# A change to a kernel

A Trainium2 kernel in Tile for eight cores. Each change is traced through the code before it is run; then its result is given, and at the end why.

## The inputs

From the reference program:

~~~python
kernel_name = 'mk_early_fusion_d1_tok_img256_r4_ef3f9c'
~~~

The reference program's inputs, by name, type and shape, before any split over the cores:

~~~text
x: bfloat16 [64, 64, 64, 1]
txt: bfloat16 [64, 32, 64]
L0_tok_p_w: bfloat16 [32, 3]
L0_tok_p_b: bfloat16 [32]
L0_tok_fw: bfloat16 [4, 2, 32, 32, 12, 12, 2]
L0_tok_w1_w: bfloat16 [4, 32, 32]
L0_tok_w1_b: bfloat16 [4, 32]
L0_tok_w2_w: bfloat16 [4, 32, 32]
L0_tok_w2_b: bfloat16 [4, 32]
L0_tok_q1_w: bfloat16 [4, 32]
L0_tok_q1_b: bfloat16 [4]
L0_tok_q2_w: bfloat16 [1, 4]
L0_tok_q2_b: bfloat16 [1]
L0_ffn_Wg: bfloat16 [64, 8]
L0_ffn_bg: bfloat16 [8]
L0_ffn_bias: bfloat16 [8]
L0_ffn_W1: bfloat16 [8, 64, 128]
L0_ffn_b1: bfloat16 [8, 128]
L0_ffn_W2: bfloat16 [8, 128, 64]
L0_ffn_b2: bfloat16 [8, 64]
~~~

## The kernel

This version passes the check below.

~~~python
import numpy as np
import ml_dtypes
from concourse import mybir, bass
import concourse.tile as tile
BF = mybir.dt.bfloat16
F32 = mybir.dt.float32
F16 = mybir.dt.float16
ACTF = mybir.ActivationFunctionType
ALU = mybir.AluOpType
AX = mybir.AxisListType
SH = ("core_a", "core_b", "hbm")
GROUPS = [list(range(8))]
def input_shard_spec():
    return {"x": (SH, None, None, None), "txt": (SH, None, None)}
def _consts():
    bf = ml_dtypes.bfloat16
    f = {}
    n = np.arange(64)
    kx = np.concatenate([np.arange(12), np.arange(52, 64)])
    ky = np.arange(12)
    phx = 2 * np.pi * np.outer(kx, n) / 64
    phy = 2 * np.pi * np.outer(ky, n) / 64
    cx, sx = np.cos(phx) / 8, np.sin(phx) / 8
    cy, sy = np.cos(phy) / 8, np.sin(phy) / 8
    E = np.zeros((4, 32, 2, 2, 64))
    E[:, :24, 0, 0], E[:, :24, 0, 1] = cx, sx
    E[:, :24, 1, 0], E[:, :24, 1, 1] = -sx, cx
    perm = [(r % 4) * 6 + r // 4 for r in range(24)] + list(range(24, 32))
    f["E"] = E[:, perm].reshape(128, 256)
    w = np.where(ky == 0, 1.0, 2.0)[:, None]
    Cy = np.zeros((4, 16, 2, 2, 2, 2, 32))
    for o in range(2):
        Cy[:, :12, o, 0, :, o, :] = (w * cy).reshape(12, 2, 32)
        Cy[:, 1:12, o, 1, :, o, :] = (-2 * sy[1:]).reshape(11, 2, 32)
        Cy[:, 12, o, 0, :, o, :] = 8.0
    f["Cy"] = Cy.reshape(128, 256)
    Fy = np.zeros((2, 2, 32, 2, 12, 2))
    for o in range(2):
        Fy[:, o, :, 0, :, o] = cy.T.reshape(2, 32, 12)
        Fy[:, o, :, 1, :, o] = -sy.T.reshape(2, 32, 12)
    f["Fy"] = Fy.reshape(128, 48)
    Fx = np.zeros((2, 64, 2, 24, 2, 2))
    for b in range(2):
        Fx[b, :, 0, :, 0, b], Fx[b, :, 0, :, 1, b] = cx.T, -sx.T
        Fx[b, :, 1, :, 0, b], Fx[b, :, 1, :, 1, b] = sx.T, cx.T
    f["Fx"] = Fx.reshape(128, 192)
    F0 = np.zeros((2, 64, 2, 24))
    F0[:, :, 0], F0[:, :, 1] = cx.T, -sx.T
    f["F0"] = F0.reshape(128, 48)
    Y0 = np.zeros((2, 64, 12, 2))
    Y0[0, :, :, 0], Y0[0, :, :, 1] = cy.T, -sy.T
    Y0[1, :, :, 0], Y0[1, :, :, 1] = sy.T, cy.T
    f["Y0"] = Y0.reshape(128, 24)
    names16 = ["E", "Cy", "Fy", "Fx", "F0", "Y0"]
    c16 = np.concatenate([f[k] for k in names16], axis=1).astype(np.float16)
    off16, o = {}, 0
    for k in names16:
        off16[k] = (o, f[k].shape[1])
        o += f[k].shape[1]
    g = {}
    g["I"] = np.eye(128)
    p = np.arange(128)
    mV = np.zeros((2, 32, 2, 2, 2, 2))
    for t in range(2):
        mV[t, :, 0, 0, t, 0] = 1
        mV[t, :, 0, 1, t, 1] = 1
        mV[t, :, 1, 0, t, 1] = 1
        mV[t, :, 1, 1, t, 0] = -1
    g["mV"] = mV.reshape(128, 8)
    g["mY"] = (p[:, None] % 32 == np.arange(32)[None, :])
    mX = np.zeros((128, 2, 32))
    for yh in range(2):
        for y in range(32):
            mX[yh * 32 + y, yh, y] = 1
    g["mX"] = mX.reshape(128, 64)
    So = np.zeros((128, 16, 2, 2, 32))
    for q in range(16):
        for o2 in range(2):
            So[q * 2 + o2, q, :, o2, :] = 1
    g["So"] = So.reshape(128, 2048)
    e0 = np.zeros((128, 128))
    e0[0, 0::32] = 1
    g["e0"] = e0
    U = np.zeros((2, 64, 65))
    for d in range(63):
        U[:, d, d] = 1
        U[:, d, 63] = -1
    U[:, 63, 64] = 1
    g["U"] = U.reshape(128, 65)
    lin = np.linspace(0.0, 1.0, 64)
    GX = np.fft.rfft2(np.broadcast_to(lin[:, None], (64, 64)), norm="ortho")
    GY = np.fft.rfft2(np.broadcast_to(lin[None, :], (64, 64)), norm="ortho")
    rows = np.zeros((5, 24, 12, 2))
    for r, z in ((0, GX), (1, GY)):
        v = np.stack([z[kx][:, :12].real, z[kx][:, :12].imag], -1)
        hi = v.astype(bf).astype(np.float64)
        rows[r] = hi
        rows[r + 2] = v - hi
    rows[4, 0, 0, 0] = 64.0
    rows = rows.reshape(5, 4, 6, 3, 4, 2).transpose(0, 1, 4, 2, 3, 5).reshape(5, 576)
    gxr = np.zeros((5, 512))
    row = np.tile(lin, 8)
    hi = row.astype(bf).astype(np.float64)
    gxr[0], gxr[1] = hi, row - hi
    cg = np.concatenate([rows, gxr, np.full((5, 8), 64.0)], axis=1).astype(bf)
    cs = g.pop("So")[:32].astype(bf)
    namesb = ["I", "mV", "mY", "mX", "e0", "U"]
    cb = np.concatenate([np.asarray(g[k], np.float64) for k in namesb], axis=1).astype(bf)
    offb, o = {}, 0
    for k in namesb:
        offb[k] = (o, g[k].shape[1])
        o += g[k].shape[1]
    gy = lin.reshape(2, 32).T
    gyp = np.tile(gy, (4, 1)).astype(np.float32)
    return c16, off16, cb, offb, cg, cs, gyp
def kernel(tc, ins, outs):
    nc = tc.nc
    c16_np, off16, cb_np, offb, cg_np, cs_np, gy_np = _consts()
    c16_d = nc.inline_tensor(c16_np, name="c16")
    cb_d = nc.inline_tensor(cb_np, name="cbf")
    cg_d = nc.inline_tensor(cg_np, name="cgr")
    cs_d = nc.inline_tensor(cs_np, name="cso")
    gy_d = nc.inline_tensor(gy_np, name="cgy")
    out = outs[0]
    ins = {k: v[tuple(slice(None) for _ in v.shape)] for k, v in ins.items()}
    ET = mybir.EngineType
    from contextlib import ExitStack
    with ExitStack() as es:
        cp = es.enter_context(tc.sbuf_pool(name="cp", bufs=1))
        wp = es.enter_context(tc.sbuf_pool(name="wp", bufs=2))
        qp = es.enter_context(tc.psum_pool(name="qp", bufs=2))
        es1 = es.enter_context(ExitStack())
        gp = es1.enter_context(tc.psum_pool(name="gp", bufs=6))
        cnt = [0]
        def G(shape, dt=F32):
            cnt[0] += 1
            return gp.tile(shape, dt, name=f"g{cnt[0]}", tag="g")
        def QB():
            cnt[0] += 1
            return qp.tile([128, 512], F32, name=f"q{cnt[0]}", tag="Q")
        x_sb = cp.tile([128, 4, 64], BF, name="x_sb")
        nc.sync.dma_start(out=x_sb[:], in_=ins["x"].rearrange("(q b) x y o -> (b x) q (y o)", b=2))
        c16 = cp.tile([128, c16_np.shape[1]], F16, name="c16s")
        nc.scalar.dma_start(out=c16[:], in_=c16_d[:, :])
        warm = cp.tile([1, 1], F32, name="warm")
        nc.vector.memset(warm[:], 0.0)
        nc.scalar.activation(warm[:], warm[:], ACTF.Exp)
        cb = cp.tile([128, cb_np.shape[1]], BF, name="cbs")
        cg = cp.tile([5, cg_np.shape[1]], BF, name="cgs")
        cs = cp.tile([32, cs_np.shape[1]], BF, name="css")
        def C16(k):
            o, n = off16[k]
            return c16[:, o:o + n]
        def CB(k):
            o, n = offb[k]
            return cb[:, o:o + n]
        pw = ins["L0_tok_p_w"]
        pw0b = cp.tile([128, 32, 3], BF, name="pw0b")
        nc.sync.dma_start(out=pw0b[:].rearrange("p i c -> p (i c)"),
                          in_=pw.rearrange("i c -> (i c)").unsqueeze(0).to_broadcast([128, 96]))
        prow = cp.tile([5, 32], BF, name="prow")
        for a in range(2):
            nc.gpsimd.dma_start(out=prow[a * 2:a * 2 + 2], in_=pw[:, 1:3].rearrange("i c -> c i"))
        nc.gpsimd.dma_start(out=prow[4:5], in_=ins["L0_tok_p_b"].unsqueeze(0))
        nc.sync.dma_start(out=cg[:], in_=cg_d[:, :])
        fw = ins["L0_tok_fw"]
        wr = []
        def load_fw(l, behind=None):
            raw = wp.tile([128, 32, 72, 2], BF, name="raw", tag="raw")
            if behind is not None:
                nc.vector.tensor_copy(raw[:, 0, 0, :], behind[:, 0, 0:2])
            for h in range(2):
                for mh in range(2):
                    g0 = (h * 2 + mh) * 32
                    nc.sync.dma_start(
                        out=raw[g0:g0 + 32].rearrange("p o m c -> p o (m c)"),
                        in_=fw[l, h, :, :, mh * 6:(mh + 1) * 6].rearrange("i o x y c -> i o (x y c)"),
                    )
            return raw
        def sort_fw(l, raw):
            w = wp.tile([128, 72, 32, 2], BF, name=f"wr{l}", tag="wr")
            src = raw[:].rearrange("p o m c -> p o (m c)").bitcast(F32).rearrange("p o m -> p m o")
            dst = w[:].rearrange("p m o c -> p m (o c)").bitcast(F32)
            if l == 0:
                nc.vector.tensor_copy(dst[:, 0:38], src[:, 0:38])
                nc.scalar.copy(dst[:, 38:61], src[:, 38:61])
                nc.gpsimd.tensor_copy(dst[:, 61:72], src[:, 61:72])
            else:
                for a in range(0, 72, 12):
                    nc.gpsimd.tensor_copy(dst[:, a:a + 12], src[:, a:a + 12])
            wr.append(w)
        raw0 = load_fw(0)
        w1n = cp.tile([32, 4, 32], BF, name="w1n")
        txt_sb = cp.tile([128, 2, 64], BF, name="txt_sb")
        txt_r = ins["txt"].rearrange("b (q s) d -> (b q) (s d)", s=2)
        nc.gpsimd.dma_start(out=txt_sb[:].rearrange("p s d -> p (s d)"), in_=txt_r)
        nc.gpsimd.dma_start(out=w1n[:], in_=ins["L0_tok_w1_w"].rearrange("l o i -> o l i"))
        nc.gpsimd.dma_start(out=cb[:], in_=cb_d[:, :])
        brow = cp.tile([128, 4, 64], BF, name="brow")
        nc.vector.memset(brow[:].rearrange("p l n -> p (l n)").bitcast(F32), 0.0)
        nc.gpsimd.dma_start(out=brow[0:1, :, 0:32], in_=ins["L0_tok_w1_b"].unsqueeze(0))
        w2n = cp.tile([32, 4, 32], BF, name="w2n")
        nc.gpsimd.dma_start(out=w2n[:], in_=ins["L0_tok_w2_w"].rearrange("l o i -> o l i"))
        w2br = cp.tile([1, 4, 32], BF, name="w2br")
        nc.scalar.dma_start(out=w2br[:], in_=ins["L0_tok_w2_b"].unsqueeze(0))
        pcol = cp.tile([32, 8], BF, name="pcol")
        q1T = cp.tile([32, 4], BF, name="q1T")
        nc.scalar.dma_start(out=q1T[:], in_=ins["L0_tok_q1_w"].rearrange("m i -> i m"))
        nc.scalar.dma_start(out=pcol[:, 0:3], in_=pw[:, :])
        nc.scalar.dma_start(out=pcol[:, 3:4], in_=ins["L0_tok_p_b"].unsqueeze(1))
        P_sb, D_sb = [], []
        for h in range(2):
            p_ = cp.tile([128, 2, 3, 8, 32], BF, name=f"P_sb{h}")
            nc.vector.memset(p_[:].rearrange("p u g j k -> p (u g j k)").bitcast(F32), 0.0)
            P_sb.append(p_)
            d = cp.tile([128, 2, 16, 16, 2], BF, name=f"D_sb{h}")
            nc.gpsimd.memset(d[:].rearrange("p c q k o -> p (c q k o)").bitcast(F32), 0.0)
            D_sb.append(d)
        Xbd = [cp.tile([128, 4, 18, 4, 8], BF, name=f"Xbd{h}") for h in range(2)]
        nc.vector.memset(Xbd[0][:].rearrange("p q n g j -> p (q n g j)").bitcast(F32), 0.0)
        nc.gpsimd.memset(Xbd[1][:].rearrange("p q n g j -> p (q n g j)").bitcast(F32), 0.0)
        load = [0.0, 0.0]
        def pick(n):
            a, d = load[0] + 60 + 0.833 * n, load[1] + 75 + 1.04 * n
            if a <= d:
                load[0] = a
                return 0
            load[1] = d
            return 1
        def ev(o, i, n, relu=False):
            if pick(n) == 0:
                if relu:
                    nc.scalar.activation(o, i, ACTF.Relu)
                else:
                    nc.scalar.copy(o, i)
            elif relu:
                nc.vector.tensor_scalar(o, i, 0.0, None, op0=ALU.max)
            else:
                nc.vector.tensor_copy(o, i)
        L0w = cp.tile([128, 24, 32], BF, name="L0w")
        nc.vector.tensor_tensor(
            L0w[:], C16("Y0").unsqueeze(2).to_broadcast([128, 24, 32]),
            pw0b[:, :, 0].unsqueeze(1).to_broadcast([128, 24, 32]), op=ALU.mult)
        t0 = [G([128, 96]) for _ in range(2)]
        for bp in range(4):
            for b2 in range(2):
                for ri in range(2):
                    nc.tensor.matmul(
                        t0[b2][ri * 64:ri * 64 + 64, bp * 24:bp * 24 + 24],
                        x_sb[b2 * 64:b2 * 64 + 64, bp, :],
                        C16("F0")[b2 * 64:b2 * 64 + 64, ri * 24:ri * 24 + 24],
                        start=True, stop=True)
        T0 = cp.tile([128, 24, 4, 2], BF, name="T0")
        for b2 in range(2):
            (nc.scalar.copy if b2 else nc.vector.tensor_copy)(
                T0[:, :, :, b2], t0[b2][:].rearrange("p (q k) -> p k q", k=24))
        X_sb = [[cp.tile([128, 4, 144], BF, name=f"X_sb{i}{h}") for h in range(2)] for i in range(2)]
        hps = [G([128, 288]) for _ in range(4)]
        for q in range(4):
            for g in range(4):
                nc.tensor.matmul(
                    hps[q][g * 32:g * 32 + 32, :], prow[:, :],
                    cg[0:5, (g * 4 + q) * 36:(g * 4 + q) * 36 + 36].unsqueeze(2).to_broadcast([5, 36, 8]),
                    start=True, stop=True, tile_position=(0, g * 32))
        for q in range(4):
            for g3 in range(3):
                for c in range(2):
                    for g in range(4):
                        ky = g3 * 4 + q
                        o = hps[q][g * 32:g * 32 + 32, :].rearrange(
                            "p (k y c b) -> p k y c b", k=6, y=3, c=2)[:, :, g3, c, :]
                        nc.tensor.matmul(
                            o, L0w[:, ky * 2 + c, :],
                            T0[:, g * 6:g * 6 + 6].rearrange("p k q b -> p k (q b)"),
                            start=False, stop=True, skip_group_check=True)
        def spread(i, h):
            for g in range(4):
                o = Xbd[h][g * 32:g * 32 + 32, :, :, g].rearrange("p q n j -> p (q n) j").bitcast(F32)
                s_ = X_sb[i][h][g * 32:g * 32 + 32].rearrange("p q (n j) -> p (q n) j", j=8).bitcast(F32)
                if g % 2:
                    nc.scalar.copy(o, s_)
                    load[0] += 330
                else:
                    nc.vector.tensor_copy(o, s_)
                    load[1] += 220
        for h in range(2):
            for q in range(4):
                ev(X_sb[0][h][:, q].rearrange("p (n b) -> p n b", b=4),
                   hps[q][:].rearrange("p (n b) -> p n b", b=8)[:, :, h * 4:h * 4 + 4], 144)
            spread(0, h)
        nc.gpsimd.dma_start(out=pcol[:, 4:8], in_=ins["L0_tok_w2_b"].rearrange("l i -> i l"))
        nc.gpsimd.dma_start(out=cs[:], in_=cs_d[:, :])
        q1b = cp.tile([128, 1], BF, name="q1b")
        q2p = cp.tile([128, 1], BF, name="q2p")
        nc.gpsimd.dma_start(out=q1b[:], in_=ins["L0_tok_q1_b"].unsqueeze(1).to_broadcast([4, 32]))
        nc.gpsimd.dma_start(out=q2p[:], in_=ins["L0_tok_q2_w"].rearrange("o m -> m o").to_broadcast([4, 32]))
        q2b = cp.tile([128, 1], BF, name="q2b")
        nc.gpsimd.dma_start(out=q2b[:], in_=ins["L0_tok_q2_b"].unsqueeze(0).to_broadcast([128, 1]))
        gyp = cp.tile([128, 2], F32, name="gyp")
        nc.gpsimd.dma_start(out=gyp[:], in_=gy_d[:, :])
        raws = {}
        def load_after(l):
            raws[l] = load_fw(l, X_sb[0][0])
        w1e = cp.tile([32, 4, 2, 32, 2], BF, name="w1e")
        for t in range(2):
            nc.vector.tensor_copy(w1e[:, :, t], w1n[:].unsqueeze(3).to_broadcast([32, 4, 32, 2]))
        w2e = cp.tile([32, 4, 4, 32], BF, name="w2e")
        V = cp.tile([128, 4, 2, 4, 32], BF, name="V")
        def prep_V():
            vps = G([128, 4, 32])
            for l in range(4):
                nc.tensor.matmul(vps[:, l], w1e[:, l].rearrange("p t o c -> p (t o c)"), CB("I")[0:32, 0:32], start=True, stop=True)
            for l in range(4):
                nc.vector.tensor_tensor(
                    V[:, l].rearrange("p a b o -> p (a b) o"), vps[:, l].unsqueeze(1).to_broadcast([128, 8, 32]),
                    CB("mV").unsqueeze(2).to_broadcast([128, 8, 32]), op=ALU.mult)
        W2T = cp.tile([128, 4, 32], BF, name="W2T")
        lA = []
        A_sb = cp.tile([32, 16], BF, name="A_sb")
        Abc = cp.tile([128, 16, 16], BF, name="Abc")
        Q = [None, None]
        qbias = cp.tile([128, 2], F32, name="qbias")
        q2blk = cp.tile([128, 32], BF, name="q2blk")
        q2pf = cp.tile([128, 2], F32, name="q2pf")
        def prep_w2():
            for l in range(4):
                nc.vector.tensor_copy(w2e[:, l], w2n[:, l].unsqueeze(1).to_broadcast([32, 4, 32]))
            w2ps = G([128, 4, 32])
            for l in range(4):
                nc.tensor.matmul(w2ps[:, l], w2e[:, l].rearrange("p r c -> p (r c)"), CB("I")[0:32, 0:32], start=True, stop=True)
            nc.scalar.copy(W2T[:], w2ps[:])
        def prep_A():
            aps = G([32, 16])
            for l in range(4):
                nc.tensor.matmul(aps[:, l * 4:l * 4 + 4], w2n[:, l], q1T[:], start=True, stop=True)
            nc.vector.tensor_copy(A_sb[:], aps[:])
            abc = G([128, 16, 16])
            for q in range(16):
                nc.tensor.matmul(abc[:, q], cs[:, q * 128:q * 128 + 128], A_sb[:], start=True, stop=True)
            nc.scalar.copy(Abc[:], abc[:])
        def make_lA(l):
            t = cp.tile([128, 16, 4, 32], BF, name=f"lA{l}")
            for q in range(0, 16, 4):
                nc.gpsimd.tensor_tensor(
                    t[:, q:q + 4],
                    Abc[:, q:q + 4, l * 4:l * 4 + 4].unsqueeze(3).to_broadcast([128, 4, 4, 32]),
                    CB("mY").unsqueeze(1).unsqueeze(1).to_broadcast([128, 4, 4, 32]), op=ALU.mult)
            lA.append(t)
        gxl = cp.tile([2, 128], BF, name="gxl")
        lX = cp.tile([64, 2, 4, 32], BF, name="lX")
        xT = cp.tile([64, 512], BF, name="xT")
        def prep_Q():
            q1e = cp.tile([32, 4, 32], BF, name="q1e")
            nc.vector.tensor_copy(q1e[:], q1T[:].unsqueeze(2).to_broadcast([32, 4, 32]))
            pw1d = cp.tile([32, 2], BF, name="pw1d")
            nc.vector.tensor_copy(pw1d[:], pcol[:, 1:2].to_broadcast([32, 2]))
            pw0e = cp.tile([32, 64], BF, name="pw0e")
            nc.vector.tensor_copy(pw0e[:], pcol[:, 0:1].to_broadcast([32, 64]))
            nc.vector.tensor_copy(q2pf[:, 0:1], q2p[:])
            nc.vector.tensor_copy(q2pf[:, 1:2], q2b[:])
            nc.vector.tensor_scalar(q2blk[:], CB("mY"), q2pf[:, 0:1], None, op0=ALU.mult)
            q1ef = q1e[:].rearrange("p m y -> p (m y)")
            xtp = G([64, 512], BF)
            for bp in range(4):
                nc.tensor.transpose(xtp[:, bp * 128:bp * 128 + 128], x_sb[:, bp, :], CB("I"))
            nc.scalar.copy(xT[:], xtp[:])
            sm = G([128, 256])
            nc.tensor.matmul(sm[:, 0:8], q1ef, pcol[:], start=True, stop=True)
            nc.tensor.matmul(sm[0:64, 8:12], pw0e[:], q1T[:], start=True, stop=True)
            nc.tensor.matmul(sm[0:2, 128:256], pw1d[:], q1ef, start=True, stop=True)
            bt = cp.tile([128, 12], F32, name="bt")
            nc.vector.tensor_copy(bt[:, 0:8], sm[:, 0:8])
            nc.vector.tensor_copy(bt[0:64, 8:12], sm[0:64, 8:12])
            nc.vector.tensor_copy(gxl[:], sm[0:2, 128:256])
            cst = cp.tile([128, 1], F32, name="cst")
            nc.vector.reduce_sum(cst[:], bt[:, 3:8], axis=AX.X)
            for m in range(4):
                nc.vector.tensor_scalar(lX[:, :, m], CB("mX")[0:64].rearrange("p (h y) -> p h y", h=2), bt[0:64, 8 + m:9 + m], None, op0=ALU.mult)
            nc.vector.tensor_tensor(cst[:], cst[:], q1b[:], op=ALU.add)
            nc.vector.tensor_scalar(qbias[:], gyp[:], bt[:, 2:3], cst[:], op0=ALU.mult, op1=ALU.add)
        def init_Q():
            for yh in range(2):
                Q[yh] = QB()
                nc.tensor.matmul(Q[yh][:], gxl[:], cg[0:2, 576:1088], start=True, stop=True, skip_group_check=True)
                nc.tensor.matmul(Q[yh][:], lX[:, yh].rearrange("p m y -> p (m y)"), xT[:], start=False, stop=True, skip_group_check=True)
        NT = 6
        h_all = cp.tile([128, NT, 64], F32, name="h_all")
        f_all = cp.tile([128, NT, 64], F32, name="f_all")
        pwc = cp.tile([128, 8], F32, name="pwc")
        nc.gpsimd.memset(pwc[:], -0.5)
        qT = cp.tile([128, NT, 128], BF, name="qT")
        Vt = {}
        Kt = {}
        def stats(src, n, nm):
            bs = wp.tile([128, n, 6], F32, name=nm + "bs", tag=nm + "bs")
            mv = wp.tile([128, n, 2], F32, name=nm + "mv", tag=nm + "mv")
            for i in range(n):
                nc.vector.bn_stats(bs[:, i], src[:, i])
            for i in range(n):
                nc.vector.bn_aggr(mv[:, i], bs[:, i])
            return mv
        def scale(src, n, nm):
            mv = stats(src, n, nm)
            var = mv[:, :, 1]
            ta = wp.tile([128, n], F32, name=nm + "ta", tag=nm + "ta")
            nc.vector.tensor_scalar(ta[:], var, 1e-5, 1e-24, op0=ALU.add, op1=ALU.mult)
            v64 = wp.tile([128, n], F32, name=nm + "v6", tag=nm + "v6")
            nc.vector.tensor_scalar(v64[:], var, 64.0, None, op0=ALU.mult)
            nc.vector.tensor_tensor(ta[:], v64[:], ta[:], op=ALU.max)
            sc = wp.tile([128, n], F32, name=nm + "sc", tag=nm + "sc")
            nc.gpsimd.tensor_tensor(sc[:], ta[:], pwc[:, 0:n], op=ALU.pow)
            return mv, v64, sc
        def keys(mv, v64, sc, t0_, n, nm, PT):
            mine = cp.tile([128, 2 * n, 64], BF, name=nm + "mine")
            f = f_all[:, t0_:t0_ + n]
            for i in range(n):
                nc.vector.tensor_scalar(mine[:, i], h_all[:, t0_ + i], mv[:, i, 0:1], sc[:, i:i + 1], op0=ALU.subtract, op1=ALU.mult)
            nc.vector.memset(mine[:, 0:n, 63:64], 1.0)
            kp = PT()
            for i in range(n // 2):
                nc.tensor.matmul(kp[:, i * 128:i * 128 + 128], mine[:, 2 * i:2 * i + 2].rearrange("p a d -> p (a d)"), CB("I"), start=True, stop=True)
            for i in range(n):
                nc.vector.tensor_scalar(f[:, i], h_all[:, t0_ + i], mv[:, i, 0:1], sc[:, i:i + 1], op0=ALU.subtract, op1=ALU.mult)
            nc.scalar.copy(mine[:, n:2 * n].rearrange("p a d -> p (a d)"), kp[:, 0:n * 64])
            evt = cp.tile([128, 8, 2 * n * 64], BF, name=nm + "ev")
            with tc.collective(replica_groups=GROUPS, shared_outs=[evt[:]], sems=1) as cc:
                (recv,) = cc.sems
                k = cc.remote_dma_broadcast_einops(
                    evt[:], mine[:].rearrange("p a d -> p (a d)"), remote_sem=recv, repeat="R p f -> S p R f")
                cc.wait_inc(recv, k, acquire=[evt[:]])
            qd = wp.tile([128, n, 2, 64], BF, name=nm + "qd", tag=nm + "qd")
            mx = wp.tile([128, n], F32, name=nm + "mx", tag=nm + "mx")
            nc.vector.tensor_tensor(mx[:], v64[:], sc[:], op=ALU.mult)
            nc.vector.scalar_tensor_tensor(mx[:], mx[:], -1.0, sc[:], op0=ALU.mult, op1=ALU.mult)
            for a in range(2):
                nc.vector.tensor_tensor(qd[:, :, a, 0:63], f[:, :, 0:63],
                                        f[:, :, 63:64].to_broadcast([128, n, 63]), op=ALU.subtract)
            nc.vector.tensor_copy(qd[:, :, :, 63], mx[:].unsqueeze(2).to_broadcast([128, n, 2]))
            qps = PT()
            for i in range(n):
                nc.tensor.matmul(qps[:, i * 128:i * 128 + 128], qd[:, i].rearrange("p a d -> p (a d)"), CB("I"), start=True, stop=True)
            nc.scalar.copy(qT[:, t0_:t0_ + n].rearrange("p t q -> p (t q)"), qps[:, 0:n * 128])
            for r in range(8):
                for i in range(n // 2):
                    pr = t0_ // 2 + i
                    Kt[(r, pr)] = evt[:, r, n * 64 + i * 128:n * 64 + i * 128 + 128]
                    for a in range(2):
                        Vt[(r, pr, a)] = evt[:, r, (2 * i + a) * 64:(2 * i + a) * 64 + 64]
        S = [{}, {}]
        RS = {}
        def q1_acc(l, q0, n, h=None):
            for q in range(q0, q0 + n):
                for yh in range(2):
                    o = Q[yh][:] if h is None else Q[yh][:, h * 256:h * 256 + 256]
                    i = RS[l][yh * 64:yh * 64 + 64, q]
                    nc.tensor.matmul(
                        o, lA[l][yh * 64:yh * 64 + 64, q].rearrange("p m y -> p (m y)"),
                        i.rearrange("p h n -> p (h n)") if h is None else i[:, h],
                        start=False, stop=True, skip_group_check=True)
        def mix(l, h):
            pp = [G([128, 2, 24, 8]) for _ in range(3)]
            for g3 in range(3):
                for u in range(2):
                    for k6 in range(6):
                        for t in range(2):
                            q = 2 * u + t
                            nc.tensor.matmul(
                                pp[g3][t * 64:t * 64 + 64, u, k6 * 4:k6 * 4 + 4].rearrange("p g j -> p (g j)"),
                                wr[l][:, k6 * 12 + g3 * 4 + q].rearrange("p o c -> p (o c)"),
                                Xbd[h][:, q, k6 * 3 + g3].rearrange("p g j -> p (g j)"),
                                start=True, stop=True)
                ev(P_sb[h][:, :, g3, :, 0:24].rearrange("p u j k -> p u k j"), pp[g3][:], 384)
        def st1(l, h):
            dps = [G([128, 512]) for _ in range(2)]
            for kk in range(6):
                g3, u = kk // 2, kk % 2
                for c in range(2):
                    nc.tensor.matmul(
                        dps[kk // 3][:, (kk % 3) * 128:(kk % 3) * 128 + 128],
                        P_sb[h][:, u, g3, c * 4:c * 4 + 4].rearrange("p j k -> p (j k)"),
                        V[:, l, c].rearrange("p a o -> p (a o)"),
                        start=(c == 0), stop=(c == 1))
            nc.tensor.matmul(dps[1][:, 384:448], CB("e0"), brow[:, l], start=True, stop=True)
            for t in range(2):
                nk = 6 + t
                o = D_sb[h][:].rearrange("p c q k o -> p (c q) k o")[:, :, t * 6:t * 6 + nk, :].rearrange(
                    "p n k o -> p k n o")
                ev(o, dps[t][:, 0:nk * 64].rearrange("p (k n o) -> p k n o", n=32, o=2), nk * 64)
        def st2(l, h):
            S[h]["T"] = T_sb = wp.tile([128, 2, 4, 4, 64], BF, name="T_sb", tag="T_sb")
            tps = [G([128, 2, 4, 64]) for _ in range(4)]
            for og in range(4):
                for c in range(2):
                    for bq in range(4):
                        nc.tensor.matmul(
                            tps[bq][:, :, og, :],
                            D_sb[h][bq * 32:bq * 32 + 32, c, og * 4:og * 4 + 4].rearrange("p q k o -> p (q k o)"),
                            C16("E")[bq * 32:bq * 32 + 32, c * 128:c * 128 + 128],
                            start=(c == 0), stop=(c == 1))
            for bq in range(4):
                ev(T_sb[:].rearrange("p r g b x -> p (r g) b x")[:, :, bq, :],
                   tps[bq][:].rearrange("p r g x -> p (r g) x"), 512)
        def st3(l, h, ogp):
            if ogp == 0 and h == 0:
                RS[l] = wp.tile([128, 16, 2, 256], BF, name="r_sb", tag="r_sb")
            r_sb, T_sb = RS[l], S[h]["T"]
            rps = [G([128, 512]) for _ in range(4)]
            for ri in range(2):
                for q in range(4):
                    nc.tensor.matmul(
                        rps[q][:],
                        C16("Cy")[q * 32:q * 32 + 32, ri * 128:ri * 128 + 128],
                        T_sb[q * 32:q * 32 + 32, ri, ogp * 2:ogp * 2 + 2].rearrange("p g b x -> p (g b x)"),
                        start=(ri == 0), stop=(ri == 1))
            for q in range(4):
                ev(r_sb[:, ogp * 8:ogp * 8 + 8, h].rearrange("p (g q) n -> p q g n", q=4)[:, q],
                   rps[q][:].rearrange("p (g n) -> p g n", g=2), 512, relu=True)
        def f1(l, h, bl):
            r_sb = RS[l]
            if bl == 0:
                S[h]["T2"] = wp.tile([128, 2, 24, 32], BF, name="T2", tag="T2")
            for g in range(2):
                t2 = G([128, 24, 16])
                for q in range(8):
                    nc.tensor.matmul(
                        t2[:, :, q * 2:q * 2 + 2], r_sb[:, g * 8 + q, h, bl * 128:bl * 128 + 128],
                        C16("Fy"), start=True, stop=True)
                ev(S[h]["T2"][:, bl, :, g * 16:g * 16 + 16], t2[:], 384)
        def f2(l, h):
            T2 = S[h]["T2"]
            S[h]["R"] = R = wp.tile([128, 24, 3, 2, 4], BF, name="R", tag="R")
            for bl in range(2):
                rp = G([128, 24, 3, 4])
                for g3 in range(3):
                    for ri in range(2):
                        nc.tensor.matmul(
                            rp[:, :, g3, :],
                            T2[:, bl, ri * 12 + g3 * 4:ri * 12 + g3 * 4 + 4].rearrange("p k c -> p (k c)"),
                            C16("Fx")[:, ri * 96:ri * 96 + 96],
                            start=(ri == 0), stop=(ri == 1))
                ev(R[:].rearrange("p k y c b -> p (k y c) b")[:, :, bl * 2:bl * 2 + 2],
                   rp[:].rearrange("p k y (c b) -> p (k y c) b", c=2), 288)
        def w2(l, h):
            R = S[h]["R"]
            hps = [G([128, 144]) for _ in range(4)]
            for g in range(4):
                for q in range(4):
                    nc.tensor.matmul(
                        hps[q][g * 32:g * 32 + 32, :], W2T[q * 32:q * 32 + 32, l],
                        R[q * 32:q * 32 + 32, g * 6:g * 6 + 6].rearrange("p k y c b -> p (k y c b)"),
                        start=True, stop=True, tile_position=(q * 32, g * 32))
            nc.tensor.matmul(hps[0][0:32, 0:4], w2br[0:1, l], cg[0:1, 1088:1092], start=False, stop=True,
                             tile_position=(0, 0), skip_group_check=True)
            for q in range(4):
                nc.vector.tensor_tensor(X_sb[(l + 1) % 2][h][:, q], hps[q][:], X_sb[l % 2][h][:, q], op=ALU.add)
                load[1] += 230
            spread((l + 1) % 2, h)
        nc.vector.tensor_copy(h_all[:, 0:2], txt_sb[:])
        kt = scale(h_all, 2, "kt")
        QL = [(l, q) for l in range(3) for q in range(16)]
        def qpairs(n):
            for _ in range(n):
                if QL:
                    q1_acc(*QL.pop(0), 1)
        with tc.manual_schedule(engines={ET.PE, ET.Pool, ET.DVE, ET.Activation}):
            load_after(1)
            sort_fw(0, raw0)
            mix(0, 0)
            prep_V()
            st1(0, 0)
            prep_w2()
            sort_fw(1, raws[1])
            raws[2] = load_fw(2)
            st2(0, 0)
            prep_A()
            make_lA(0)
            st3(0, 0, 0)
            for slot in range(1, 9):
                h = (slot - 1) % 2
                l = (slot - 1) // 2
                h2 = 1 - h
                l2 = slot // 2
                st3(l, h, 1)
                if l2 < 4:
                    mix(l2, h2)
                if l < 3:
                    f1(l, h, 0)
                if l2 < 4:
                    st1(l2, h2)
                if l < 3:
                    f1(l, h, 1)
                if slot == 1:
                    prep_Q()
                if slot == 3:
                    keys(*kt, 0, 2, "kt", lambda: G([128, 512]))
                if slot == 7:
                    q1_acc(3, 0, 10, 0)
                if slot > 2:
                    qpairs(2)
                if l2 < 4:
                    st2(l2, h2)
                if l < 3:
                    f2(l, h)
                if slot > 1:
                    qpairs(3)
                if slot == 7:
                    q1_acc(3, 10, 6, 0)
                if l < 3:
                    w2(l, h)
                if l2 < 4:
                    st3(l2, h2, 0)
                if slot == 1:
                    init_Q()
                else:
                    qpairs(3)
                if slot == 7:
                    q1_acc(3, 0, 8, 1)
                if slot == 8:
                    q1_acc(3, 8, 8, 1)
                if slot % 2 == 1 and l < 2:
                    sort_fw(l + 2, raws[l + 2])
                    if l + 3 < 4:
                        raws[l + 3] = load_fw(l + 3)
                if slot % 2 == 0 and l < 3:
                    make_lA(l + 1)
        W1s = cp.tile([128, 4, 128], BF, name="W1s")
        W1v = ins["L0_ffn_W1"].rearrange("(j a) d e -> a d j e", a=2)
        for a in range(2):
            nc.sync.dma_start(out=W1s[a * 64:a * 64 + 64], in_=W1v[a])
        W2s = cp.tile([128, 8, 64], BF, name="W2s")
        nc.sync.dma_start(out=W2s[:], in_=ins["L0_ffn_W2"].rearrange("e h d -> h e d"))
        b1n = cp.tile([8, 128], BF, name="b1n")
        nc.sync.dma_start(out=b1n[:], in_=ins["L0_ffn_b1"])
        b1p = G([128, 8])
        nc.tensor.matmul(b1p[:], b1n[:], CB("I")[0:8, 0:8], start=True, stop=True)
        b1T = cp.tile([128, 8], F32, name="b1T")
        nc.vector.tensor_copy(b1T[:], b1p[:])
        b2r = cp.tile([1, 8, 64], BF, name="b2r")
        nc.sync.dma_start(out=b2r[:], in_=ins["L0_ffn_b2"].unsqueeze(0))
        one = cp.tile([1, 128], BF, name="one")
        nc.vector.memset(one[:], 1.0)
        Wgs = cp.tile([64, 8], BF, name="Wgs")
        nc.sync.dma_start(out=Wgs[:], in_=ins["L0_ffn_Wg"])
        gb = cp.tile([128, 2, 8], BF, name="gb")
        nc.sync.dma_start(out=gb[:, 0], in_=ins["L0_ffn_bg"].unsqueeze(0).to_broadcast([128, 8]))
        nc.sync.dma_start(out=gb[:, 1], in_=ins["L0_ffn_bias"].unsqueeze(0).to_broadcast([128, 8]))
        gbs = cp.tile([128, 8], F32, name="gbs")
        nc.vector.tensor_tensor(gbs[:], gb[:, 0], gb[:, 1], op=ALU.add)
        zrow = cp.tile([1, 128], BF, name="zrow")
        nc.vector.memset(zrow[:], 0.0)
        es1.close()
        sp = es.enter_context(tc.psum_pool(name="sp", bufs=2))
        ap = es.enter_context(tc.psum_pool(name="ap", bufs=1))
        att = ap.tile([128, 2, 512], F32, name="att")
        ATT = [att[:, 0, 0:256], att[:, 1, 0:256], att[:, 0, 256:512]]
        def scores(blk, prs2):
            s = sp.tile([128, 2, 512], F32, name="s", tag="s")
            for k, (r, p) in enumerate(prs2):
                for a in range(2):
                    nc.tensor.matmul(
                        s[:, a, k * 256:k * 256 + 256], Kt[(r, p)][a * 64:a * 64 + 64, :],
                        qT[a * 64:a * 64 + 64, blk * 2:blk * 2 + 2].rearrange("p t q -> p (t q)"), start=True, stop=True)
            pt = wp.tile([128, 2, 512], BF, name="pt", tag="pt", bufs=3)
            nc.scalar.activation(pt[:], s[:], ACTF.Exp)
            return blk, prs2, pt
        def values(blk, prs2, pt):
            for k, (r, p) in enumerate(prs2):
                for a in range(2):
                    nc.tensor.matmul(ATT[blk][a * 64:a * 64 + 64], Vt[(r, p, a)], pt[:, a, k * 256:k * 256 + 256],
                                     start=False, stop=True, skip_group_check=True)
        TX = [[(2 * i, 0), (2 * i + 1, 0)] for i in range(4)]
        IM = [[(2 * i, p), (2 * i + 1, p)] for p in (1, 2) for i in range(4)]
        def epilogue(blk):
            t0 = blk * 2
            at = wp.tile([128, 256], BF, name="at", tag="at")
            nc.vector.tensor_copy(at[:], ATT[blk])
            yield 1
            un = QB()
            unv = un[:, 0:130].rearrange("p (t d) -> p t d", t=2)
            for i in range(2):
                nc.tensor.matmul(unv[:, i], at[:, i * 128:i * 128 + 128], CB("U"), start=True, stop=True)
            dn1 = wp.tile([128, 2, 1], F32, name="dn1", tag="dn1")
            nc.vector.tensor_copy(dn1[:], unv[:, :, 64:65])
            fc = wp.tile([128, 2, 64], F32, name="fc", tag="fc")
            for i in range(2):
                nc.vector.scalar_tensor_tensor(fc[:, i], f_all[:, t0 + i], dn1[:, i], unv[:, i, 0:64], op0=ALU.mult, op1=ALU.add)
            flo = wp.tile([128, 2], F32, name="flo", tag="flo")
            nc.vector.tensor_scalar(flo[:], dn1[:, :, 0], 5e-12, None, op0=ALU.mult)
            nc.vector.tensor_tensor(flo[:], flo[:], flo[:], op=ALU.mult)
            sq = wp.tile([128, 2, 64], F32, name="sq", tag="sq")
            ss = wp.tile([128, 2], F32, name="ss", tag="ss")
            nc.vector.tensor_tensor(sq[:], fc[:], fc[:], op=ALU.mult)
            nc.vector.reduce_sum(ss[:], sq[:], axis=AX.X)
            nc.vector.tensor_tensor(ss[:], ss[:], flo[:], op=ALU.max)
            rn = wp.tile([128, 2], F32, name="rn", tag="rn")
            nc.gpsimd.tensor_tensor(rn[:], ss[:], pwc[:, 0:2], op=ALU.pow)
            h1 = wp.tile([128, 2, 64], F32, name="h1", tag="h1")
            for i in range(2):
                nc.vector.scalar_tensor_tensor(h1[:, i], fc[:, i], rn[:, i:i + 1], h_all[:, t0 + i], op0=ALU.mult, op1=ALU.add)
            mv = stats(h1, 2, "e")
            vr = wp.tile([128, 2], F32, name="vr", tag="vr")
            nc.vector.tensor_scalar(vr[:], mv[:, :, 1], 1e-5, None, op0=ALU.add)
            rs = wp.tile([128, 2], F32, name="rs", tag="rs")
            nc.gpsimd.tensor_tensor(rs[:], vr[:], pwc[:, 0:2], op=ALU.pow)
            x2 = wp.tile([128, 2, 64], BF, name="x2", tag="x2")
            for i in range(2):
                nc.vector.tensor_scalar(x2[:, i], h1[:, i], mv[:, i, 0:1], rs[:, i:i + 1], op0=ALU.subtract, op1=ALU.mult)
            yield 5
            xp = QB()
            for i in range(2):
                for a in range(2):
                    nc.tensor.matmul(xp[a * 64:a * 64 + 64, i * 128:i * 128 + 128], x2[:, i], CB("I"), start=True, stop=True)
            xT2 = wp.tile([128, 256], BF, name="xT2", tag="xT2")
            nc.vector.tensor_copy(xT2[:], xp[:, 0:256])
            yield 1
            lg = QB()
            lgv = lg[:, 0:16].rearrange("p (t e) -> p t e", t=2)
            for i in range(2):
                nc.tensor.matmul(lgv[:, i], xT2[0:64, i * 128:i * 128 + 128], Wgs[:], start=True, stop=True)
            ls = wp.tile([128, 2, 8], F32, name="ls", tag="ls")
            nc.vector.tensor_tensor(ls[:], lgv, gbs[:].unsqueeze(1).to_broadcast([128, 2, 8]), op=ALU.add)
            hh = wp.tile([128, 8, 256], BF, name="hh", tag="hh")
            for jj in range(2):
                hp_ = [QB(), QB()]
                for j in range(2):
                    for a in range(2):
                        nc.tensor.matmul(hp_[a][:, j * 256:j * 256 + 256], W1s[a * 64:a * 64 + 64, jj * 2 + j],
                                         xT2[a * 64:a * 64 + 64], start=True, stop=True)
                for j in range(2):
                    for a in range(2):
                        e = (jj * 2 + j) * 2 + a
                        if a == 0 and blk == 2:
                            nc.scalar.activation(hh[:, e], hp_[a][:, j * 256:j * 256 + 256], ACTF.Relu, bias=b1T[:, e:e + 1])
                        else:
                            nc.vector.tensor_scalar(hh[:, e], hp_[a][:, j * 256:j * 256 + 256], b1T[:, e:e + 1], 0.0, op0=ALU.add, op1=ALU.max)
                if jj == 0:
                    yield 2
            m8 = wp.tile([128, 2, 8], F32, name="m8", tag="m8")
            for i in range(2):
                nc.vector.max(m8[:, i], ls[:, i])
            ex = wp.tile([128, 2, 8], F32, name="ex", tag="ex")
            nc.vector.tensor_tensor(ex[:], ls[:], m8[:, :, 0:1].to_broadcast([128, 2, 8]), op=ALU.subtract)
            nc.scalar.activation(ex[:], ex[:], ACTF.Exp)
            mk = wp.tile([128, 2, 8], F32, name="mk", tag="mk")
            nc.vector.tensor_tensor(mk[:], ls[:], m8[:, :, 1:2].to_broadcast([128, 2, 8]), op=ALU.is_ge)
            nc.vector.tensor_tensor(mk[:], mk[:], ex[:], op=ALU.mult)
            dn = wp.tile([128, 2], F32, name="dn", tag="dn")
            nc.vector.reduce_sum(dn[:], mk[:], axis=AX.X)
            nc.vector.reciprocal(dn[:], dn[:])
            cw = wp.tile([128, 2, 8], F32, name="cw", tag="cw")
            nc.vector.tensor_tensor(cw[:], mk[:], dn[:].unsqueeze(2).to_broadcast([128, 2, 8]), op=ALU.mult)
            yield 2
            om = cp.tile([128, 2, 64], BF, name=f"om{blk}")
            yc = wp.tile([128, 2, 8, 64], BF, name="yc", tag="yc")
            for i in range(2):
                yp = QB()
                ypv = yp[:].rearrange("p (e d) -> p e d", e=8)
                nc.tensor.matmul(yp[:], one[:], b2r[:].rearrange("p e d -> p (e d)"), start=True, stop=True, skip_group_check=True)
                for e in range(8):
                    nc.tensor.matmul(ypv[:, e], hh[:, e, i * 128:i * 128 + 128], W2s[:, e], start=False, stop=True, skip_group_check=True)
                nc.vector.tensor_tensor(yc[:, i], ypv, cw[:, i].unsqueeze(2).to_broadcast([128, 8, 64]), op=ALU.mult)
            yield 2
            yo = QB()
            for i in range(2):
                for e in range(8):
                    nc.tensor.matmul(yo[:, i * 64:i * 64 + 64], CB("I"), yc[:, i, e], start=(e == 0), stop=(e == 7))
            nc.vector.tensor_tensor(om[:].rearrange("p t d -> p (t d)"), yo[:, 0:128], h1[:].rearrange("p t d -> p (t d)"), op=ALU.add)
            ov = nc.dram_tensor(f"ov{blk}", [8, 128, 128], BF)[:, :, :]
            with tc.collective(replica_groups=GROUPS, shared_outs=[ov], sems=1) as cc:
                (recv,) = cc.sems
                k = cc.remote_dma_broadcast_einops(ov, om[:].rearrange("p t d -> p (t d)"), remote_sem=recv, repeat="R p f -> S R p f")
                cc.wait_inc(recv, k, acquire=[ov])
            s0 = 64 if blk == 0 else (blk - 1) * 32
            for r0 in (0, 4):
                eng = nc.scalar if blk == 2 and r0 else nc.sync
                eng.dma_start(out=out[r0 * 8:r0 * 8 + 32, s0:s0 + 32, :].rearrange("n s d -> n (s d)"),
                              in_=ov[r0:r0 + 4].rearrange("r (b q) f -> (r b) (q f)", b=8))
        state = {"prev": None, "pend": []}
        def run(blk, prs2):
            cur = scores(blk, prs2)
            if state["prev"]:
                values(*state["prev"])
            state["prev"] = cur
            for g in list(state["pend"]):
                g[1] -= 1
                if g[1] <= 0:
                    g[1] = next(g[0], None)
                    if g[1] is None:
                        state["pend"].remove(g)
        def flush():
            values(*state["prev"])
            state["prev"] = None
        with tc.manual_schedule(engines={ET.PE}):
            for b in range(2):
                nc.tensor.matmul(att[:, b], zrow[:], cg[0:1, 0:512], start=True, stop=True, skip_group_check=True)
            run(0, TX[0])
            Qr = cp.tile([128, 2, 512], BF, name="Qr")
            for kk in range(2):
                qi = [Q[yh][:].rearrange("p (b x) -> p b x", b=8)[:, :, kk * 32:kk * 32 + 32].rearrange(
                    "p b (q k) -> p b q k", k=2) for yh in range(2)]
                qo = [Qr[:, yh, kk * 256:kk * 256 + 256].rearrange("p (k b q) -> p b q k", k=2, b=8) for yh in range(2)]
                nc.scalar.activation(qo[0], qi[0], ACTF.Relu, bias=qbias[:, 0:1])
                nc.vector.tensor_scalar(qo[1], qi[1], qbias[:, 1:2], 0.0, op0=ALU.add, op1=ALU.max)
            hp = QB()
            hpv = hp[:, 0:256].rearrange("p (k h y) -> p k h y", k=4, h=2)
            for k in range(4):
                for yh in range(2):
                    nc.tensor.matmul(hpv[:, k, yh], Qr[:, yh, k * 128:k * 128 + 128], q2blk[:], start=True, stop=True)
            nc.vector.tensor_scalar(h_all[:, 2:6].rearrange("p k d -> p (k d)"), hp[:, 0:256], q2pf[:, 1:2], None, op0=ALU.add)
            ki = scale(h_all[:, 2:6], 4, "ki")
            for i in range(1, 4):
                run(0, TX[i])
            flush()
            keys(*ki, 2, 4, "ki", QB)
            nc.gpsimd.tensor_scalar(f_all[:], f_all[:], 4.0, None, op0=ALU.mult)
            for blk, prs in ((1, TX), (0, IM), (1, IM), (2, TX + IM)):
                for pr in prs:
                    run(blk, pr)
                if prs is not TX:
                    if blk == 2:
                        flush()
                    state["pend"].append([epilogue(blk), 1])
            while state["pend"]:
                for g in list(state["pend"])[::-1]:
                    if next(g[0], None) is None:
                        state["pend"].remove(g)
~~~

## The check

Each version is built for the chip and then run in the instruction-level simulator with its race detector on. The run must end, and the outputs must be finite and agree with the reference within bounds. A version can fail by a data race, a semaphore race, a deadlock, NaN or inf, wrong values, a read of memory that it has not written, or a refusal by the build. The simulator fills memory that was never written with NaN and refuses most reads of bytes that still belong to an earlier tile. Tile gives a tile its slot at its first write; tiles of one tag take their slots in the order in which the code first writes them, while other ready work may be reordered; a deadlock over slots is found when the kernel is built. The race detector takes semaphore waits and drains, with what follows from them, as order. Queue order serves between TensorE's matmuls and transposes, except in the row-tile case below; on another engine it does not order a compute instruction's write after an earlier compute instruction's read, whatever the distance. It also counts as data races, when nothing orders them, two engines on one PSUM bank and 32-partition quadrant, reads included; two matmuls from different row tiles of one tiling mode into one bank and quadrant; and two Pool instructions in which different Q7 cores both read or both write the same 16 partitions, the cores being counted from each operand's start partition. A wait on an engine's compute instruction covers its earlier compute instructions. Most reads of SBUF or PSUM bytes last written under another tensor's name are refused, padding included.

## Change 1, to the kernel above

~~~diff
--- before.py
+++ after.py
@@ -660,7 +660,7 @@
                     nc.tensor.matmul(
                         s[:, a, k * 256:k * 256 + 256], Kt[(r, p)][a * 64:a * 64 + 64, :],
                         qT[a * 64:a * 64 + 64, blk * 2:blk * 2 + 2].rearrange("p t q -> p (t q)"), start=True, stop=True)
-            pt = wp.tile([128, 2, 512], BF, name="pt", tag="pt", bufs=3)
+            pt = wp.tile([128, 2, 512], BF, name="pt", tag="pt", bufs=4)
             nc.scalar.activation(pt[:], s[:], ACTF.Exp)
             return blk, prs2, pt
         def values(blk, prs2, pt):
@@ -753,18 +753,21 @@
             om = cp.tile([128, 2, 64], BF, name=f"om{blk}")
             yc = wp.tile([128, 2, 8, 64], BF, name="yc", tag="yc")
             for i in range(2):
-                yp = QB()
-                ypv = yp[:].rearrange("p (e d) -> p e d", e=8)
-                nc.tensor.matmul(yp[:], one[:], b2r[:].rearrange("p e d -> p (e d)"), start=True, stop=True, skip_group_check=True)
+                for e0 in (0, 4):
+                    yp = QB()
+                    ypv = yp[:, 0:256].rearrange("p (e d) -> p e d", e=4)
+                    nc.tensor.matmul(yp[:, 0:256], one[:], b2r[:, e0:e0 + 4].rearrange("p e d -> p (e d)"), start=True, stop=True, skip_group_check=True)
+                    for e in range(4):
+                        nc.tensor.matmul(ypv[:, e], hh[:, e0 + e, i * 128:i * 128 + 128], W2s[:, e0 + e], start=False, stop=True, skip_group_check=True)
+                    nc.vector.tensor_tensor(yc[:, i, e0:e0 + 4], ypv, cw[:, i, e0:e0 + 4].unsqueeze(2).to_broadcast([128, 4, 64]), op=ALU.mult)
+                    yield 1
+            for i in range(2):
+                yo = QB()
                 for e in range(8):
-                    nc.tensor.matmul(ypv[:, e], hh[:, e, i * 128:i * 128 + 128], W2s[:, e], start=False, stop=True, skip_group_check=True)
-                nc.vector.tensor_tensor(yc[:, i], ypv, cw[:, i].unsqueeze(2).to_broadcast([128, 8, 64]), op=ALU.mult)
-            yield 2
-            yo = QB()
-            for i in range(2):
-                for e in range(8):
-                    nc.tensor.matmul(yo[:, i * 64:i * 64 + 64], CB("I"), yc[:, i, e], start=(e == 0), stop=(e == 7))
-            nc.vector.tensor_tensor(om[:].rearrange("p t d -> p (t d)"), yo[:, 0:128], h1[:].rearrange("p t d -> p (t d)"), op=ALU.add)
+                    nc.tensor.matmul(yo[:, 0:64], CB("I"), yc[:, i, e], start=(e == 0), stop=(e == 7))
+                nc.vector.tensor_tensor(om[:, i], yo[:, 0:64], h1[:, i], op=ALU.add)
+                if i == 0:
+                    yield 1
             ov = nc.dram_tensor(f"ov{blk}", [8, 128, 128], BF)[:, :, :]
             with tc.collective(replica_groups=GROUPS, shared_outs=[ov], sems=1) as cc:
                 (recv,) = cc.sems
@@ -775,22 +778,21 @@
                 eng = nc.scalar if blk == 2 and r0 else nc.sync
                 eng.dma_start(out=out[r0 * 8:r0 * 8 + 32, s0:s0 + 32, :].rearrange("n s d -> n (s d)"),
                               in_=ov[r0:r0 + 4].rearrange("r (b q) f -> (r b) (q f)", b=8))
-        state = {"prev": None, "pend": []}
+        lag, pend = [], []
         def run(blk, prs2):
-            cur = scores(blk, prs2)
-            if state["prev"]:
-                values(*state["prev"])
-            state["prev"] = cur
-            for g in list(state["pend"]):
+            lag.append(scores(blk, prs2))
+            if len(lag) > 2:
+                values(*lag.pop(0))
+            for g in list(pend):
                 g[1] -= 1
                 if g[1] <= 0:
                     g[1] = next(g[0], None)
                     if g[1] is None:
-                        state["pend"].remove(g)
+                        pend.remove(g)
         def flush():
-            values(*state["prev"])
-            state["prev"] = None
-        with tc.manual_schedule(engines={ET.PE}):
+            while lag:
+                values(*lag.pop(0))
+        with tc.manual_schedule(engines={ET.PE, ET.Activation}):
             for b in range(2):
                 nc.tensor.matmul(att[:, b], zrow[:], cg[0:1, 0:512], start=True, stop=True, skip_group_check=True)
             run(0, TX[0])
@@ -813,14 +815,14 @@
             flush()
             keys(*ki, 2, 4, "ki", QB)
             nc.gpsimd.tensor_scalar(f_all[:], f_all[:], 4.0, None, op0=ALU.mult)
-            for blk, prs in ((1, TX), (0, IM), (1, IM), (2, TX + IM)):
+            for blk, prs, end in ((1, TX[:2], 0), (0, IM, 1), (1, TX[2:] + IM, 1), (2, TX + IM, 1)):
                 for pr in prs:
                     run(blk, pr)
-                if prs is not TX:
+                if end:
                     if blk == 2:
                         flush()
-                    state["pend"].append([epilogue(blk), 1])
-            while state["pend"]:
-                for g in list(state["pend"])[::-1]:
+                    pend.append([epilogue(blk), 2])
+            while pend:
+                for g in pend[::-1]:
                     if next(g[0], None) is None:
-                        state["pend"].remove(g)
+                        pend.remove(g)
~~~

### Trace

1. Hunks in diff order.
 - `pt`: `bufs=3` becomes `bufs=4`, SBUF tag `pt`.
 - Epilogue tail: `yp` is split into two 256-column halves per token tile (tag `Q`, 2 banks), `yo` becomes one tile per `i`, and yields of 1 are added; touches `yc`, `om`, `cw`, `b2r`, `W2s`.
 - `run`/`flush`: `state` is replaced by lists `lag` and `pend`, so `values` trails `scores` by two.
 - `manual_schedule` for the last part gains `ET.Activation`.
 - The block list becomes `(1, TX[:2], 0), (0, IM, 1), (1, TX[2:] + IM, 1), (2, TX + IM, 1)`, and epilogues start with countdown 2.

2. Space. The extra `pt` buffer costs 2*512*2 = 2048 B per partition. Pool `cp` comes to about 86,288 B with 32-byte padding (largest: `lA` 16,384, `Xbd` 9,216, `kiev` 8,192). Pool `wp` comes to about 117,696 B (`r_sb` 32,768, `raw` 18,432, `wr` 18,432, `pt` and `hh` 8,192 each). The total is near 203,984 B. The Trainium skill's SBUF page gives about 208 KiB usable, 212,992 B, so about 9 KB is left. PSUM is unchanged: `s` 4 banks, `att` 2, `Q` 2.

3. Can `pt` slots run out with the deeper lag? `lag.append(scores(blk, prs2))` writes pt(i) while pt(i-1) and pt(i-2) are still in `lag`; `if len(lag) > 2: values(*lag.pop(0))` issued values(i-3) in the previous run. Three are live and there are four slots. Trip 0: one live; trip 2: three live, then values(0); trip 4 takes slot 0, whose reader values(0) stands before scores(3) in TensorE order. For `s`, two slots: s(i) needs only exp(i-2), which has no later dependence. No cycle.

4. Does an epilogue read `ATT[blk]` before its last accumulation? After the eighth IM run of block 0, `lag` holds IM[6] and IM[7] of block 0. Next run: values(IM[6]), countdown 2 to 1. Second run: values(IM[7]) is issued first, then the countdown reaches 0 and `nc.vector.tensor_copy(at[:], ATT[blk])` is traced. The same count holds for block 1. For block 2, `flush()` empties `lag` before the append. A countdown of 1 would have been too early; 2 is exact.

5. Is each block's coverage whole? Block 0: TX[0] to TX[3] before the keys, then IM. Block 1: TX[:2], then TX[2:] + IM. Block 2: all. Each has 12 pairs-of-ranks. The mixed order is harmless because `lag` carries `blk`. The TX[:2] runs need `qT` tiles 2 and 3, which `keys(*ki, ...)` writes before them.

6. Epilogue overlap against `wp` tags of two slots. Number runs from 1 after block 0's end. Epilogue 0 resumes at runs 2, 3, 8, 9, 11, 13, 14, 15, 16, 17, 18 and ends at 18. Epilogue 1 is appended after run 10 and resumes at 12, 13, 18, 19, 21; it still waits at run 22. Epilogue 2 is added after run 22. Its third tile of each tag (`h1`, `hh`, `cw`) takes epilogue 0's slot, already finished. At most two are alive at once. `om` has its own name per block.

7. Is a `Q` bank held over a yield? `un`, `xp` and `lg` are consumed before their yields. The two `hp_` tiles are evacuated before the `yield 2`. Each half `yp` is read by its `tensor_tensor` before `yield 1`; each `yo` is read by the add into `om` before its yield. So an interleaved epilogue always finds slots whose last readers precede it in code order.

8. Shapes and accumulation in the split. `b2r[:, e0:e0 + 4]` flattens to [1, 256], matching `yp[:, 0:256]`; `ypv` is [128, 4, 64]; `cw[:, i, e0:e0 + 4]` broadcasts to [128, 4, 64]. At e0=4, e=3 the expert index is 7, the last. The bias matmul has `start=True`; per the Trainium skill's PSUM page it clears the bank's bits and sets those of its columns, so the eight-expert halves add onto the bias. `yo` uses start at e=0 and stop at e=7 in its own tile. All eight `yc` experts of an `i` are written earlier, under the name `yc`.

9. Does in-order ScalarE close a cycle? Its order is exp TX[0], the two `Qr` relus, further exps, the copies into `mine` and `qT`, then exps with the epilogues' `ex` between. Each input comes from TensorE or VectorE instructions earlier in code order; `ex` needs `ls`, from `lg`, traced two steps before. `hp` needs a `Q` slot released by the `Qr` readers, which precede it. The `nc.scalar.dma_start` of block 2 waits on the last collective, and is traced last: in the tail loop epilogue 1 has six steps left and epilogue 2 eleven or more, so nothing on ScalarE queues behind it. The earlier schedule already held `keys` with ScalarE in order.

10. PSUM conflicts. ATT[0] and ATT[2] share bank 0 of `att`, but while epilogue 0 copies, block 1 accumulates in bank 1; the copy and later block 2 matmuls touch one tensor, where same-bank pairs of two engines are serialized. `s` keeps one bank per row tile `a`, and `hp_[a]` likewise. For block 2, ScalarE reads only `hp_[0]` and VectorE only `hp_[1]`.

11. Names and list handling. No use of `state` remains; `list(pend)` and `pend[::-1]` are copies, so `remove` skips nothing. Every yield is an integer.

12. Weighing: no fault was found. The riskiest new access is the copy of `ATT[blk]` under a lag of two, closed by `pend.append([epilogue(blk), 2])` together with `values` preceding the countdown loop. ScalarE's fixed order is the next risk, and its dependences all point backwards in code. The forecast is a pass.

Verdict before the run: it passes the check (chance of passing: 88 in 100).

### Result

The version passed the check.

## Why change 1 passed

A near version deadlocked:

~~~text
concourse.bass_interp.DeadlockException: Deadlock detected!
Tile q240_3339 (needed by I-3341, InstMatmult from kernel.py::727) is waiting for a slot of tag 'Q' of pool 'qp' (bufs=2); all of that tag's slots are held by q237_3326, q239_3338.
If the tiles on a line above must be live at the same time, raise bufs= for their tag or give some of them another tag.
Core 0, ins I-3342, InstMatmult from kernel.py::727 deadlocked waiting for instruction I-3341, InstMatmult from kernel.py::727 to start in instruction I-3342
Core 0, ins I-3343, InstMatmult from kernel.py::727 deadlocked waiting for instruction I-3342, InstMatmult from kernel.py::727 to start in instruction I-3343
[cut]
~~~

From that version to this one:

~~~diff
--- before.py
+++ after.py
@@ -754,20 +754,19 @@
             yc = wp.tile([128, 2, 8, 64], BF, name="yc", tag="yc")
             for i in range(2):
-                yp = QB()
-                ypv = yp[:].rearrange("p (e d) -> p e d", e=8)
-                nc.tensor.matmul(yp[:], one[:], b2r[:].rearrange("p e d -> p (e d)"), start=True, stop=True, skip_group_check=True)
+                for e0 in (0, 4):
+                    yp = QB()
+                    ypv = yp[:, 0:256].rearrange("p (e d) -> p e d", e=4)
+                    nc.tensor.matmul(yp[:, 0:256], one[:], b2r[:, e0:e0 + 4].rearrange("p e d -> p (e d)"), start=True, stop=True, skip_group_check=True)
+                    for e in range(4):
+                        nc.tensor.matmul(ypv[:, e], hh[:, e0 + e, i * 128:i * 128 + 128], W2s[:, e0 + e], start=False, stop=True, skip_group_check=True)
+                    nc.vector.tensor_tensor(yc[:, i, e0:e0 + 4], ypv, cw[:, i, e0:e0 + 4].unsqueeze(2).to_broadcast([128, 4, 64]), op=ALU.mult)
+                    yield 1
+            for i in range(2):
+                yo = QB()
                 for e in range(8):
-                    if e == 4 and blk < 2:
-                        yield 1
-                    nc.tensor.matmul(ypv[:, e], hh[:, e, i * 128:i * 128 + 128], W2s[:, e], start=False, stop=True, skip_group_check=True)
-                nc.vector.tensor_tensor(yc[:, i], ypv, cw[:, i].unsqueeze(2).to_broadcast([128, 8, 64]), op=ALU.mult)
-                yield 1
-            yo = QB()
-            for i in range(2):
-                for e in range(8):
-                    nc.tensor.matmul(yo[:, i * 64:i * 64 + 64], CB("I"), yc[:, i, e], start=(e == 0), stop=(e == 7))
-                if i == 0 and blk < 2:
+                    nc.tensor.matmul(yo[:, 0:64], CB("I"), yc[:, i, e], start=(e == 0), stop=(e == 7))
+                nc.vector.tensor_tensor(om[:, i], yo[:, 0:64], h1[:, i], op=ALU.add)
+                if i == 0:
                     yield 1
-            nc.vector.tensor_tensor(om[:].rearrange("p t d -> p (t d)"), yo[:, 0:128], h1[:].rearrange("p t d -> p (t d)"), op=ALU.add)
             ov = nc.dram_tensor(f"ov{blk}", [8, 128, 128], BF)[:, :, :]
             with tc.collective(replica_groups=GROUPS, shared_outs=[ov], sems=1) as cc:
~~~

The likeliest place to break was tag `Q`, two slots, under interleaved epilogues. TensorE follows code order here, so a `Q` tile left unfinished at a `yield` keeps its slot while the other epilogue issues. The step with `hp_ = [QB(), QB()]` needs both slots.

The passing version keeps no `Q` tile across a `yield`: each four-expert `yp` is read by its `tensor_tensor` before `yield 1`, and each `yo` by the add into `om`.

The near version yielded with a `Q` tile unfinished (inside the `yp` accumulation, `if e == 4 and blk < 2: yield 1`, and after `i == 0` of `yo`). Traced by hand, the tail loop runs `pend[::-1]`, epilogue 2 first. In its round 3, epilogue 2 takes `xp`, then epilogue 1 opens `yp` for `i = 1` and yields. In round 4, epilogue 2 takes `lg`, then two `hp_` tiles. That fits the message: q237 is the open `yp`, q238 the finished `lg`, q239 and q240 the `hp_` pair. Which tile each number names is inferred from creation order. The `yp` matmuls that must run before q237 can be read and freed stand behind the blocked one in TensorE order. The rule, that the tag's slots were all held, comes from the message; the order comes from `manual_schedule` and the code. The near version gives no program.

On a chip. No chip run of this version is shown, and a pass in the simulator leaves that open.

The trace in hindsight. The forecast was right. Step 7 decided it: every `Q` tile is read before its yield, so an interleaved epilogue finds free slots. The near version's message confirms that this was the live risk; step 12 ranked the `ATT` copy and ScalarE's order above it.

Step 9 is false in "`lg`, traced two steps before": `ls` and `lg` are traced in the step of run 9 and `ex` in the next one, run 11, so one `yield` lies between. The backward dependence still holds. Its list of ScalarE's order also leaves out block 2's relus into `hh`; their inputs come earlier in code order too. Step 8 is false in "eight-expert halves": each `yp` half holds four experts, as `b2r[:, e0:e0 + 4]` shows, and the adding onto the bias is as the step says.

The pass settles, for the simulator, that the countdown of 2, the four `pt` slots and the space suffice and that ScalarE's fixed order closes no cycle; it does not confirm the byte counts. No step rested on left-out lines.

To carry over. When generators that share a two-slot PSUM tag are interleaved on a fixed TensorE order, check at each `yield` that no tile of the tag still awaits its last matmul or read, above all against a step that takes both slots at once.
